# Mamba block followed by attention and a top-two mixture of experts

A Trainium2 kernel in Tile, and a series of changes to it. Each change is traced through the code, then its result is given.

The kernel runs a Mamba block over 4 × 1,024 tokens, then attention, then routing to 16 experts with 512 slots each. The steps after a scan, attention pieces and routing steps are Python generators that `piece` advances in turn, streams stopped at `yield USE` first and the others after them, so matmuls of one stream lie between the steps of another. A condition `mild > 0` chooses attention without row maxima, and `cmp.Else()` holds the version with them. Many work tiles in PSUM come from one-slot pools such as `bank` and `bank_z`, so each tile must be read before the next one is written. Tokens reach their expert through scatters into the DRAM tile `xin`, and Tile's tracked dependencies together with the explicit `wait_for` edges order those scatters against the loads in `experts`.

## The inputs

The reference program's inputs, by name, type and shape:

~~~text
L0_attn_x: float32 [4, 1024, 128]
L0_attn_in_proj_w: float32 [512, 128]
L0_attn_conv_w: float32 [256, 4]
L0_attn_conv_b: float32 [256]
L0_attn_x_proj_w: float32 [33, 256]
L0_attn_A_log: float32 [256, 16]
L0_attn_D_param: float32 [256]
L0_attn_dt_w: float32 [256, 1]
L0_attn_dt_b: float32 [256]
L0_attn_out_w: float32 [128, 256]
L0_attn_ln_g: float32 [256]
L0_attn_ln_b: float32 [256]
L0_ffn_ln1_w: float32 [128]
L0_ffn_ln1_b: float32 [128]
L0_ffn_q_w: float32 [128, 128]
L0_ffn_q_b: float32 [128]
L0_ffn_k_w: float32 [128, 128]
L0_ffn_k_b: float32 [128]
L0_ffn_v_w: float32 [128, 128]
L0_ffn_v_b: float32 [128]
L0_ffn_o_w: float32 [128, 128]
L0_ffn_o_b: float32 [128]
L0_ffn_ln2_w: float32 [128]
L0_ffn_ln2_b: float32 [128]
L0_ffn_router_w: float32 [128, 16]
L0_ffn_fc1_w: float32 [16, 128, 512]
L0_ffn_fc1_b: float32 [16, 512]
L0_ffn_fc2_w: float32 [16, 512, 128]
L0_ffn_fc2_b: float32 [16, 128]
~~~

## The kernel

This version passes the check below. Parts that the changes do not touch are left out, as marked.

~~~python
from collections import deque
from contextlib import ExitStack
from itertools import chain
from types import SimpleNamespace as Step
import concourse.bass as bass
import concourse.tile as tile
from concourse import mybir
from concourse._compat import with_exitstack
F32 = mybir.dt.float32
BF16 = mybir.dt.bfloat16
I32 = mybir.dt.int32
AF = mybir.ActivationFunctionType
ALU = mybir.AluOpType
AX = mybir.AxisListType
PSUM = bass.MemoryType.PSUM
DRAM = bass.MemoryType.DRAM
P = 128
B, L, D = 4, 1024, 128
T = B * L
NT = T // P
TPB = L // P
DI = 256
NC2 = DI // P
NS = 16
NTAP = 4
NI, NR = 4, 32
NG_S, NJ = NS // NI, P // NR
HL = L // 2
TPH = HL // P
H, HD = 16, 8
VW = H * (HD + 1) + 32 - HD - 1
GQ, HG = 2, 8
NG = 4
E, F = 16, 512
NFC = F // P
EARLY = 12
CAP = 2 * (-(-T // E))
NSLOT = E * CAP
LN_EPS = 1e-5
QSCALE = HD ** -0.5
KEEP = 1.0 - 0.2
F32_EPS = 1.1920928955078125e-07
BIG = 3.0e38
NPART, NPAIR = 3, 9
USE = 1
SCORE_MAX = 40.0
@with_exitstack
def mamba_then_moe_block_kernel(ctx: ExitStack, tc: tile.TileContext, a: dict, out: bass.AP):
    nc = tc.nc
    const = ctx.enter_context(tc.tile_pool(name="const", bufs=1))
    dram = ctx.enter_context(tc.tile_pool(name="dram", bufs=1, space=DRAM))
    def load(name, shape, src, pool=const):
        t = pool.tile(shape, F32, tag=name, name=name)
        nc.sync.dma_start(t, src)
        return t
    def load_columns(name, vec, n, pool=const):
        return load(name, [P, n], vec.rearrange("(n p) -> p n", p=P), pool)
    def load_rows(name, vec, n):
        return load(name, [P, n], vec.unsqueeze(0).partition_broadcast(P))
    mean_col = const.tile([P, 1], F32, tag="mean_col", name="mean_col")
    nc.vector.memset(mean_col, 1.0 / DI)
    one_col = const.tile([P, 1], F32, tag="one_col", name="one_col")
    nc.vector.memset(one_col, 1.0)
    neg_half = const.tile([P, TPB], F32, tag="neg_half", name="neg_half")
    nc.vector.memset(neg_half, -0.5)
    xin = dram.tile([NSLOT + 2 * T, D + 1], F32, tag="xin", name="xin")
    eout = dram.tile([3 * T + NSLOT, D], F32, tag="eout", name="eout")
    rest_d = dram.tile([T, D], F32, tag="rest_d", name="rest_d")
    x2_d = dram.tile([T, D], F32, tag="x2_d", name="x2_d")
    def to_tokens(dst, t0, src):
        n = src.shape[1]
        nc.sync.dma_start(dst[t0 * P : (t0 + n) * P, :].rearrange("(i p) d -> p i d", p=P), src)
    scan_done = []
    def clear_slots(ph):
        rows = 8
        p1 = ph.enter_context(tc.tile_pool(name="clear", bufs=1))
        clear = p1.tile([P, rows, D + 1], F32, tag="clear", name="clear")
        nc.gpsimd.memset(clear, 0.0)
        slot = p1.tile([P, NSLOT // P], I32, tag="clear_i", name="clear_i")
        nc.gpsimd.iota(slot, pattern=[[P * rows, NSLOT // (P * rows)], [1, rows]], base=2 * T, channel_multiplier=rows)
        for i in range(NSLOT // (P * rows)):
            yield
            nc.gpsimd.tensor_copy(clear[:, :, D], slot[:, i * rows : (i + 1) * rows])
            for dst, src in ((xin, clear), (eout, clear[:, :, 0:D])):
                if dst is xin or i < 2 * T // (P * rows):
                    sent = nc.sync.dma_start(
                        dst[i * P * rows : (i + 1) * P * rows, :].rearrange("(p r) d -> p r d", r=rows), src
                    )
                    wait_for(sent.ins, [scan_done[-1]] if scan_done else [])
    def scatter(dst, rows, src, group):
        ins = nc.gpsimd.indirect_dma_start(
            out=dst[:, :], out_offset=bass.IndirectOffsetOnAxis(ap=rows, axis=0), in_=src, in_offset=None
        ).ins
        if group is None:
            return ins
        if group[1]:
            first = group[1][0]
            tc.declare_no_dep(ins, group=group[0], keep=[first], reason="rows of a group are all different")
            wait_for(ins, [first])
        tc.add_to_no_dep_group(group[0], ins)
        group[1].append(ins)
        return ins
    def wait_for(ins, others):
        for other in others:
            tc.add_manual_dep(
                ins, other.name,
                mybir.DependencyInfo(mybir.DependencyClass.Sync, mybir.DependencyReason.DATA),
                reason="all rows are written",
            )
    def inv_std(pool, var, n, tag):
        ve = pool.tile([P, n], F32, tag=tag + "_ve", name=tag + "_ve")
        nc.vector.tensor_scalar(ve, var, LN_EPS, None, ALU.add)
        r = pool.tile([P, n], F32, tag=tag + "_rs", name=tag + "_rs")
        nc.gpsimd.tensor_tensor(r, ve, neg_half[:, :n], ALU.pow)
        return r
    def normalise(*args):
        for _ in normalise_in_pieces(*args):
            pass
    def normalise_in_pieces(pool, src, dst, n, tag):
        mv = statistics(pool, src, n, tag)
        r = inv_std(pool, mv[:, :, 1], n, tag)
        yield USE
        apply_norm(src, dst, mv, r, n)
    def statistics(pool, src, n, tag):
        st = pool.tile([P, n, 6], F32, tag=tag + "_st", name=tag + "_st")
        mv = pool.tile([P, n, 2], F32, tag=tag + "_mv", name=tag + "_mv")
        for i in range(n):
            nc.vector.bn_stats(st[:, i, :], src[:, i, :])
            nc.vector.bn_aggr(mv[:, i, :], st[:, i, :])
        return mv
    def apply_norm(src, dst, mv, r, n):
        for i in range(n):
            nc.vector.tensor_scalar(
                dst[:, i, :], src[:, i, :], mv[:, i, 0:1], r[:, i : i + 1], ALU.subtract, ALU.mult
            )
# ... lines 136 to 142 left out
    with ExitStack() as ph:
        p1 = ph.enter_context(tc.tile_pool(name="bnd", bufs=1))
        ps = ph.enter_context(tc.tile_pool(name="ps_bnd", bufs=1, space=PSUM))
        wq_pad = load("wq", [P, GQ, P], a["q_w_pad"], p1)
        wk_pad = load("wk", [P, GQ, P], a["k_w_pad"], p1)
        pn = ps.tile([P, 2, 2, GQ], F32, tag="pn", name="pn")
        for s, w in enumerate((wq_pad, wk_pad)):
            sqw = p1.tile([P, GQ, P], F32, tag=f"sqw{s}", name=f"sqw{s}")
# ... lines 151 to 155 left out
        half = p1.tile([P, 2 * GQ], F32, tag="half", name="half")
        nc.vector.memset(half, 0.5)
        nrm = p1.tile([P, 2, GQ], F32, tag="nrm", name="nrm")
# ... lines 159 to 162 left out
        off = p1.tile([P, 2, GQ], F32, tag="off", name="off")
        for s, t in enumerate((qb_pad, kb_pad)):
            nc.vector.tensor_tensor(off[:, s, :], pn[:, 1, s, :], t, ALU.add)
        neg = p1.tile([P, 2, GQ], F32, tag="neg", name="neg")
# ... lines 167 to 169 left out
        prod = p1.tile([P, GQ], F32, tag="prod", name="prod")
        nc.vector.tensor_tensor(prod, nrm[:, 0, :], nrm[:, 1, :], ALU.mult)
        pb = ps.tile([1, GQ, HG], F32, tag="pb", name="pbound")
        for g in range(GQ):
            nc.tensor.matmul(pb[:, g, :], lhsT=prod[:, g : g + 1], rhs=head_rows, start=True, stop=True)
        most = p1.tile([1, 1], F32, tag="most", name="most")
        nc.vector.tensor_reduce(most, pb.rearrange("p g h -> p (g h)"), AX.X, ALU.max)
        nc.vector.tensor_scalar(most, most, SCORE_MAX / QSCALE, None, ALU.is_lt)
        mild_i = const.tile([1, 1], I32, tag="mild", name="mild")
# ... lines 179 to 181 left out
    per_channel = {
        k: [[dram.tile([DI, HL], F32, tag=f"{k}_d{b}{hf}", name=f"{k}_d{b}{hf}") for hf in range(2)] for b in range(B)]
        for k in ("xb", "sz", "dt", "u")
    }
    bc_d = [
        [dram.tile([2, NG_S, NI, HL], F32, tag=f"bc_d{b}{hf}", name=f"bc_d{b}{hf}") for hf in range(2)]
        for b in range(B)
    ]
    def fronts(ph):
        wts = ph.enter_context(tc.tile_pool(name="front_w", bufs=1, side="right"))
        f1 = ph.enter_context(tc.tile_pool(name="front1", bufs=1, side="right"))
        ps_f = ph.enter_context(tc.tile_pool(name="ps_front", bufs=2, space=PSUM, side="right"))
        def two_banks(name):
            return ps_f.tile([P, L], F32, tag="ps_f", name=name)
        w_in = load("w_in", [P, 2 * DI], a["in_proj_wT"], wts)
        conv_w = f1.tile([P, L], F32, tag="proj", name="conv_w").rearrange("p (d k) -> p d k", k=NTAP)
# ... lines 198 to 202 left out
        w_tap = wts.tile([P, NTAP, DI], F32, tag="w_tap", name="w_tap")
        for k in range(NTAP):
            nc.vector.tensor_tensor(w_tap[:, k, :], w_in[:, 0:DI], conv_w[:, :, k], ALU.mult)
        def front(b, hfs):
            n, c0 = HL * len(hfs), HL * hfs[0]
            xT = f1.tile([P, L + NTAP - 1], F32, tag="xT", name="xT")
# ... lines 209 to 214 left out
            xb = f1.tile([P, NC2, L], F32, tag="xb", name="xb")[:, :, :n]
            sz = f1.tile([P, NC2, L], F32, tag="sz", name="sz")[:, :, :n]
# ... lines 217 to 234 left out
            proj = f1.tile([P, L], F32, tag="proj", name="proj")[:, :n]
# ... lines 236 to 244 left out
            dt = f1.tile([P, NC2, L], F32, tag="dt", name="dt")[:, :, :n]
            tmp = f1.tile([P, NC2, L], F32, tag="tmp", name="dt_tmp")[:, :, :n]
# ... lines 247 to 257 left out
            u = f1.tile([P, NC2, L], F32, tag="tmp", name="u")[:, :, :n]
# ... lines 259 to 265 left out
    def norm_pools(ph, side):
        return (
            ph.enter_context(tc.tile_pool(name="norm_w", bufs=1, side=side)),
            ph.enter_context(tc.tile_pool(name="norm2", bufs=2, side=side)),
            ph.enter_context(tc.tile_pool(name="x1_rows", bufs=4, side=side)),
        )
    def scans(ph, pools, on_loads, on_scans, on_half, spare_bank=lambda: None):
        wts = ph.enter_context(tc.tile_pool(name="ssm_w", bufs=1))
        norm_w, n2, x1_pool = pools
        s2 = ph.enter_context(tc.tile_pool(name="scan2", bufs=2))
        s3 = ph.enter_context(tc.tile_pool(name="scan3", bufs=3))
        s6 = ph.enter_context(tc.tile_pool(name="scan6", bufs=6))
        ps_y = ph.enter_context(tc.tile_pool(name="ps_y", bufs=1, space=PSUM))
        a_all = wts.tile([P, DI // NR, NS], F32, tag="a_all", name="a_all")
# ... lines 280 to 286 left out
        carry = wts.tile([P, NC2, NG_S, NJ], F32, tag="carry", name="carry")
        ln_g = load_columns("ln_g", a["ln_g"], NC2, norm_w)
        ln_b = load_columns("ln_b", a["ln_b"], NC2, norm_w)
        sel = wts.tile([P, NR], F32, tag="sel", name="sel")
        nc.vector.tensor_reduce(sel, ident.rearrange("p (r i) -> p r i", i=NI), AX.X, ALU.add)
        own = wts.tile([P, NI], F32, tag="own", name="own")
# ... lines 293 to 295 left out
        a_own = wts.tile([P, DI // NR, NG_S, NI], F32, tag="a_own", name="a_own")
# ... lines 297 to 300 left out
        a_neg = wts.tile([P, DI // NR, NG_S], F32, tag="a_neg", name="a_neg")
        nc.vector.tensor_reduce(a_neg, a_own, AX.X, ALU.add)
        w_out_b = norm_w.tile([P, NC2, D], F32, tag="w_out_b", name="w_out_b")
        for c in range(NC2):
            nc.vector.tensor_scalar(w_out_b[:, c, :], w_out[:, c, :], ln_b[:, c : c + 1], None, ALU.mult)
        def half_of_scans(b, hf):
            bt, ct = [], []
            def spread_states(s, ts, name):
                t = s6.tile([P, HL], F32, tag=name, name=name)
                nc.sync.dma_start(t, bc_d[b][hf][s, len(ts)].unsqueeze(0).to_broadcast([NR, NI, HL]))
                ts.append(t)
            y = n2.tile([P, NC2, HL], F32, tag="y", name="y")
            for m in range(NC2):
                dt = s2.tile([P, NJ, HL], F32, tag="dt_sp", name="dt_sp")
                u = s2.tile([P, NJ, HL], F32, tag="u_sp", name="u_sp")
# ... lines 316 to 330 left out
                else:
                    sz = n2.tile([P, NC2, HL], F32, tag="sz_s", name="sz_s")
                    nc.sync.dma_start(sz, per_channel["sz"][b][hf].rearrange("(c p) t -> p c t", p=P))
                    r = x1_pool.tile([P, TPH, D], F32, tag="x1", name="x1")
                    row = b * L + hf * HL
                    nc.sync.dma_start(r, a["x"][row : row + HL, :].rearrange("(i p) d -> p i d", p=P))
                    last = sz, r
                    on_loads(shifted(sz, r))
                py = ps_y.tile([P, HL], F32, tag="py", name="py")
                for g in range(NG_S):
                    yield Step(b=b, hf=hf, m=m, g=g, dt=dt, u=u, bt=bt[g], ct=ct[g], py=py, y=y, last=last if m else None)
        def project(name, sz, w):
            pt = bank(name)
            for i in range(TPH):
                for c in range(NC2):
                    nc.tensor.matmul(
                        pt[:, i * P : (i + 1) * P], lhsT=sz[:, c, i * P : (i + 1) * P], rhs=w[:, c, :],
                        start=(c == 0), stop=(c == NC2 - 1),
                    )
            return pt
        def shifted(sz, r):
            pb2 = project("pb2", sz, w_out_b)
            yield USE
            nc.vector.tensor_tensor(r, r, pb2.rearrange("p (i d) -> p i d", d=D), ALU.add)
            yield
        def after_scans(b, hf, y, sz, r):
            yield
            sqs = []
            other = spare_bank()
            for cs in ((0, 1),) if other else ((0,), (1,)):
                pts = {c: (other if c and other else bank)("pt_yc") for c in cs}
                for m in range(NC2):
                    for c in cs:
                        nc.tensor.matmul(
                            pts[c], lhsT=center[:, int(m != c), :], rhs=y[:, m, :],
                            start=(m == 0), stop=(m == NC2 - 1),
                        )
                yield USE
                for c in cs:
                    nc.vector.scalar_tensor_tensor(
                        sz[:, c, :], pts[c], ln_g[:, c : c + 1], sz[:, c, :], ALU.mult, ALU.mult
                    )
                for c in cs:
                    sq = n2.tile([P, HL], F32, tag="sq", name="sq")
                    nc.scalar.activation(sq, pts[c], AF.Square)
                    sqs.append(sq)
                yield
            pv = bank("pv")
            for i in range(TPH):
                for c in range(NC2):
                    nc.tensor.matmul(
                        pv[:, i : i + 1], lhsT=sqs[c][:, i * P : (i + 1) * P], rhs=mean_col,
                        start=(c == 0), stop=(c == NC2 - 1),
                    )
            yield USE
            rs = inv_std(n2, pv[:, 0:TPH], TPH, "ssm")
            yield
            pa = project("pa", sz, w_out)
            yield USE
            for i in range(TPH):
                nc.vector.scalar_tensor_tensor(
                    r[:, i, :], pa[:, i * P : (i + 1) * P], rs[:, i : i + 1], r[:, i, :], ALU.mult, ALU.add
                )
            mv = statistics(n2, r, TPH, "lnx")
            ve = n2.tile([P, 2, TPH], F32, tag="lnx_ve", name="lnx_ve")
            nc.vector.tensor_scalar(ve[:, 0, :], mv[:, :, 1], LN_EPS, None, ALU.add)
            nc.vector.tensor_scalar(ve[:, 1, :], mv[:, :, 1], 1.0 + LN_EPS, LN_EPS * LN_EPS, ALU.mult, ALU.add)
            inv = n2.tile([P, 2, TPH], F32, tag="lnx_rs", name="lnx_rs")
            nc.gpsimd.tensor_tensor(
                inv.rearrange("p k i -> p (k i)"), ve.rearrange("p k i -> p (k i)"), neg_half[:, : 2 * TPH], ALU.pow
            )
            yield USE
            yield from on_half(b, hf, r, lambda dst, k: apply_norm(r, dst, mv, inv[:, k, :], TPH))
        def four(t):
            return t.unsqueeze(1).to_broadcast([P, NJ, HL])
        def begin(s):
            s.h = s3.tile([P, NJ, HL], F32, tag="h", name="h")
            nc.vector.tensor_tensor(s.h, s.u, four(s.bt), ALU.mult)
            s.da = [s6.tile([P, HL], F32, tag="da", name="da") for _ in range(NJ)]
            for jl in range(NJ):
                j = NJ * s.m + jl
                nc.scalar.activation(s.da[jl], s.dt[:, jl, :], AF.Exp, scale=a_neg[:, j, s.g : s.g + 1])
# ... lines 413 to 420 left out
        def gather(s):
            nc.vector.tensor_tensor(s.h, s.h, four(s.ct), ALU.mult)
        def sums(s):
            for jl in range(NJ):
                nc.tensor.matmul(
                    s.py[jl * NR : (jl + 1) * NR, :], lhsT=sel, rhs=s.h[:, jl, :],
                    start=(s.g == 0), stop=(s.g == NG_S - 1),
                )
        def add_d(s):
            if s.g == NG_S - 1:
                nc.vector.scalar_tensor_tensor(
                    s.y[:, s.m, :], s.y[:, s.m, :], d_par[:, s.m : s.m + 1], s.py, ALU.mult, ALU.add
                )
                if s.m == NC2 - 1:
                    on_scans(after_scans(s.b, s.hf, s.y, *s.last))
# ... lines 436 to 472 left out
    parts = ctx.enter_context(tc.tile_pool(name="parts", bufs=2, space=DRAM))
    route = ctx.enter_context(tc.tile_pool(name="route", bufs=1))
    lg = route.tile([P, NT, E], F32, tag="lg", name="lg")
    def attention_weights(wts):
        wq = wts.tile([P, P], F32, tag="wq", name="wq")
        wk = wts.tile([P, P], F32, tag="wk", name="wk")
# ... lines 479 to 483 left out
        qb = wts.tile([P, 1], F32, tag="qb", name="qb")
        kb = wts.tile([P, 1], F32, tag="kb", name="kb")
# ... lines 486 to 490 left out
        sel_f = wts.tile([P, NG, D], F32, tag="wo", name="sel_f")[0 : NPART * H]
# ... lines 492 to 496 left out
        sel_b = wts.tile([NPART * H, NG, P], BF16, tag="sel_b", name="sel_b")
        nc.vector.tensor_copy(sel_b, sel_f)
        wo = load("wo", [P, NG, D], a["o_w_pad"].rearrange("g p e -> p g e"), wts)
        identb = wts.tile([P, P], BF16, tag="identb", name="identb")
        nc.vector.tensor_copy(identb, ident)
        mask_k = wts.tile([P, P], BF16, tag="mask_k", name="mask_k")
# ... lines 503 to 508 left out
    def attention(ph, weights, last_bank):
        wq, wk, qb, kb, wv, wo, wr, vb, ob, sel_b, identb, mask_k = weights
        p1 = ph.enter_context(tc.tile_pool(name="fat1", bufs=1, side="right"))
        p4 = ph.enter_context(tc.tile_pool(name="fat4", bufs=4, side="right"))
        p5 = ph.enter_context(tc.tile_pool(name="fat5", bufs=6, side="right"))
        p6 = ph.enter_context(tc.tile_pool(name="fat6", bufs=6, side="right"))
        ps_s = ph.enter_context(tc.tile_pool(name="fps_s", bufs=2, space=PSUM, side="right"))
        ps_av = ph.enter_context(tc.tile_pool(name="fps_av", bufs=1, space=PSUM, side="right"))
        def inputs(b, hf, x1, norm, made):
            if hf == 0:
                stacked = {
                    n: parts.tile([H, HD, NPAIR, L], BF16, tag=n + "_parts", name=n + "_parts") for n in ("k", "q")
                }
                made[b] = stacked, []
            stacked, vps = made[b]
            xh = p1.tile([P, 4, D], F32, tag="tok", name="xh")
            norm(xh, 1)
            yield
            pt = bank("pt_xn")
            for i in range(4):
                nc.tensor.transpose(pt[:, i * P : (i + 1) * P], xh[:, i, :], ident)
            xnT = p1.tile([P, 512], F32, tag="xnT", name="xnT")
            yield USE
            nc.scalar.activation(xnT, pt, AF.Identity, bias=ln1_b, scale=ln1_w)
            norm(x1, 0)
            yield
            def to_parts(n, i, t):
                pairs = slice(NPART * i, NPART * i + NPART) if n == "q" else slice(i, NPAIR, NPART)
                nc.sync.dma_start(
                    stacked[n][:, :, pairs, hf * 512 : (hf + 1) * 512].rearrange("h d r t -> (h d) r t"),
                    t.unsqueeze(1).to_broadcast([P, NPART, 512]),
                )
            for n, w, bias in (("k", wk, kb), ("q", wq, qb)):
                pq = bank("pq")
                nc.tensor.matmul(pq, lhsT=w, rhs=xnT, start=True, stop=True)
                hi = p1.tile([P, 512], BF16, tag="hi", name="hi")
                nc.scalar.activation(hi, pq, AF.Identity, bias=bias)
                to_parts(n, 0, hi)
                yield USE
                rest = p1.tile([P, 512], F32, tag="rest", name="rest")
                nc.vector.scalar_tensor_tensor(rest, pq, bias, hi, ALU.add, ALU.subtract)
                mid = p1.tile([P, 512], BF16, tag="mid", name="mid")
                nc.scalar.copy(mid, rest)
                to_parts(n, 1, mid)
                yield
                if n == "q":
                    pv = bank("pv")
                    for i in range(4):
                        nc.tensor.matmul(
                            pv[:, i * P : (i + 1) * P], lhsT=xnT[:, i * P : (i + 1) * P], rhs=wv, start=True, stop=True
                        )
                yield USE
                lo = p1.tile([P, 512], BF16, tag="lo", name="lo")
                nc.vector.tensor_tensor(lo, rest, mid, ALU.subtract)
                to_parts(n, 2, lo)
                if n == "k":
                    yield
            vp = p4.tile([P, 4, VW], F32, tag="vp", name="vp")
            nc.gpsimd.memset(vp, 1.0)
            nc.vector.tensor_tensor(
                vp[:, :, 0 : H * (HD + 1)].rearrange("p i (h d) -> p i h d", d=HD + 1)[:, :, :, 0:HD],
                pv.rearrange("p (i h d) -> p i h d", h=H, d=HD),
                vb.rearrange("p (h d) -> p h d", d=HD).unsqueeze(1).to_broadcast([P, 4, H, HD]), ALU.add,
            )
            vps.append(vp)
            yield
        def k_half(e, g, kh):
            ts = []
            for jp in range(2):
                h0 = 4 * g + 2 * jp
                t = p6.tile([NPAIR * HD, 2, HL], BF16, tag="kst", name="kst")
                nc.sync.dma_start(
                    t, e.stacked["k"][h0 : h0 + 2, :, :, kh * HL : (kh + 1) * HL].rearrange("h d r t -> (d r) h t")
                )
                ts.append(t)
            return ts
        def q_half(e, g):
            ts = []
            for jp in range(2):
                h0 = 4 * g + 2 * jp
                t = p4.tile([NPAIR * HD, 2, HL], BF16, tag="qst", name="qst")
                nc.sync.dma_start(
                    t, e.stacked["q"][h0 : h0 + 2, :, :, e.qt * HL : (e.qt + 1) * HL].rearrange("h d r t -> (d r) h t")
                )
                ts.append(t)
            return ts
        def stream(todo, then, rows):
            loaded = {}
            while True:
# ... lines 598 to 602 left out
                e.sums = parts.tile([H, HL], F32, tag="sums", name="sums")
                e.inv = parts.tile([NPART, H, HL], BF16, tag="inv", name="inv")
                avs = []
                for g in range(NG):
# ... lines 607 to 611 left out
                    av = ps_av.tile([P, HL], F32, tag="av", name="av")
                    def scores(ki, jp):
# ... lines 614 to 616 left out
                        pst = ps_s.tile([P, 2, HL], F32, tag="ps_s", name="pst")
# ... lines 618 to 627 left out
                        pr = p4.tile([P, 2, HL], F32, tag="pr", name="pr")
# ... lines 629 to 658 left out
                    t = p5.tile([P, HL], F32, tag="avs", name="avs")
# ... lines 660 to 670 left out
        def rest_of_half(e, avs, rows):
            yield
            rd = p1.tile([P, 64], F32, tag="hid", name="rd")
# ... lines 674 to 678 left out
            rs = p1.tile([P, NPART, 64], BF16, tag="rs", name="rs")
# ... lines 680 to 685 left out
            ih = p1.tile([NPART * H, 512], BF16, tag="hid", name="ih")
# ... lines 687 to 696 left out
            po = bank_z("po")
            for g in range(NG):
                nc.tensor.matmul(po, lhsT=wo[:, g, :], rhs=avs[g], start=(g == 0), stop=(g == NG - 1))
            del held[0:NG]
            yield from tokens_of_half(e, po, rows)
        def group_of_last(e, g, t, rows):
            yield
            if g == 0:
                e.sel = p1.tile([P, NG, 32], F32, tag="xnT", name="sel_sum")
                nc.vector.tensor_copy(
                    e.sel, ident.rearrange("p (j r) -> p j r", r=32)[:, :, HD : HD + 1].to_broadcast([P, NG, 32])
                )
                e.po = last_bank("po")
            pr2 = bank_z("pr2")
            nc.tensor.matmul(pr2, lhsT=e.sel.rearrange("p j r -> p (j r)"), rhs=t, start=True, stop=True)
            yield USE
            rd = p1.tile([P, HL], F32, tag="rest", name="rd_all")
            nc.vector.reciprocal(rd, pr2)
            nc.vector.tensor_tensor(t, t, rd, ALU.mult)
            yield
            nc.tensor.matmul(e.po, lhsT=wo[:, g, :], rhs=t, start=(g == 0), stop=(g == NG - 1))
            if g == NG - 1:
                yield from tokens_of_half(e, e.po, rows)
        def tokens_of_half(e, po, rows):
            poT = p1.tile([P, 512], F32, tag="poT", name="poT")
            nc.scalar.activation(poT, po, AF.Identity, bias=ob)
            yield
            pt = bank_z("pt_po")
            for i in range(4):
                nc.tensor.transpose(pt[:, i * P : (i + 1) * P], poT[:, i * P : (i + 1) * P], ident)
            yield USE
            t0 = e.b * TPB + e.qt * TPH
            hid = p1.tile([P, 4, D], F32, tag="hid", name="hid")
            left = e.x1
            nc.vector.tensor_tensor(hid, pt.rearrange("p (i d) -> p i d", d=D), left, ALU.add)
            x2 = p1.tile([P, 4, D], F32, tag="tok", name="x2")
            to = x2 if rows.xrow is None else rows.xrow[:, t0 : t0 + 4, 0:D]
            yield from normalise_in_pieces(p1, hid, to, 4, "ln2")
            nc.vector.tensor_tensor(left, left, hid, ALU.add)
            to_tokens(rest_d, t0, left)
            if to is x2:
                to_tokens(x2_d, t0, x2)
                rows.stored = t0 + 4
            yield
            pt = bank_z("pt_x2")
            for i in range(4):
                nc.tensor.transpose(pt[:, i * P : (i + 1) * P], to[:, i, :], ident)
            x2T = p1.tile([P, 512], F32, tag="poT", name="x2T")
            nc.scalar.activation(x2T, pt, AF.Identity, bias=ln2_b, scale=ln2_w)
            yield
            pl = bank_z("pl")
            for i in range(4):
                nc.tensor.matmul(
                    pl[:, i * E : (i + 1) * E], lhsT=x2T[:, i * P : (i + 1) * P], rhs=wr,
                    start=True, stop=True,
                )
            yield USE
            nc.vector.tensor_copy(
                lg[:, t0 : t0 + 4, :], pl[:, : 4 * E].rearrange("p (i e) -> p i e", e=E)
            )
        return inputs, stream
    def attention_with_maxima(ph):
        wts = ph.enter_context(tc.tile_pool(name="att_w", bufs=1))
        p1 = ph.enter_context(tc.tile_pool(name="att1", bufs=1))
        p2 = ph.enter_context(tc.tile_pool(name="att2", bufs=2))
        p3 = ph.enter_context(tc.tile_pool(name="att3", bufs=3))
        ps_s = ph.enter_context(tc.tile_pool(name="ps_s", bufs=2, space=PSUM))
        ps_av = ph.enter_context(tc.tile_pool(name="ps_av", bufs=1, space=PSUM))
        ps = ph.enter_context(tc.tile_pool(name="ps_att", bufs=3, space=PSUM))
        def bank(name):
            return ps.tile([P, 512], F32, tag="ps", name=name)
        keep = ph.enter_context(tc.tile_pool(name="keep", bufs=1))
        x1 = keep.tile([P, NT, D], F32, tag="x1_all", name="x1_all")
        nc.sync.dma_start(x1, rest_d.rearrange("(i p) d -> p i d", p=P))
        xt2 = keep.tile([P, NT, D], F32, tag="xt2", name="xt2")
# ... lines 772 to 781 left out
        identb = wts.tile([P, P], BF16, tag="identb", name="identb")
        nc.vector.tensor_copy(identb, ident)
        mask_q = wts.tile([P, P], BF16, tag="mask_q", name="mask_q")
        mask_k = wts.tile([P, P], BF16, tag="mask_k", name="mask_k")
# ... lines 786 to 791 left out
        for b in range(B):
            xh = p1.tile([P, TPB, D], F32, tag="xh", name="xh")
            normalise(p2, x1[:, b * TPB : (b + 1) * TPB, :], xh, TPB, "ln1")
            xnT = p1.tile([P, L], F32, tag="xnT", name="xnT")
# ... lines 796 to 802 left out
            vp = p1.tile([P, TPB, H, 32], F32, tag="vp", name="vp")
# ... lines 804 to 819 left out
            xo = p1.tile([P, TPB, D], F32, tag="xh", name="xo")
# ... lines 821 to 823 left out
            avs = [p1.tile([P, NG, 512], F32, tag=f"avs{qt}", name=f"avs{qt}") for qt in range(2)]
            for gq in range(GQ):
                qT = p2.tile([P, L], F32, tag="qT", name="qT")
                kT = p1.tile([P, L], F32, tag="kT", name="kT")
                km = p2.tile([P, HG, L], F32, tag="km", name="km")
# ... lines 829 to 838 left out
                for hf in range(2):
                    pt = bank("pt_nm")
                    for qi in range(4 * hf, 4 * hf + 4):
                        nk = (qi + 1) * P
                        nm = p2.tile([P, HG, 16], F32, tag="nm", name="nm")
                        nc.gpsimd.memset(nm, 0.0)
                        per = 2 - hf
                        for j0 in range(0, HG, per):
                            pm = ps_s.tile([P, 2, 512], F32, tag="ps_s", name="pm")
# ... lines 848 to 869 left out
                for qt in range(2):
                    nkb = 4 * (qt + 1)
                    for ga in range(HG // 4):
                        g = gq * (HG // 4) + ga
                        av = ps_av.tile([P, 512], F32, tag="av", name="av")
                        for j0 in (0, 2):
                            for ki in range(nkb):
# ... lines 877 to 879 left out
                                pst = ps_s.tile([P, 2, 512], F32, tag="ps_s", name="pst")
# ... lines 881 to 890 left out
                                pr = p3.tile([P, 2, 512], F32, tag="pr", name="pr")
# ... lines 892 to 899 left out
            for qt in range(2):
# ... lines 901 to 905 left out
                rd = p2.tile([H, 512], F32, tag="rd", name="rd")
# ... lines 907 to 920 left out
                hid = p2.tile([P, 4, D], F32, tag="hid", name="hid")
# ... lines 922 to 932 left out
                x2T = p2.tile([P, 512], F32, tag="x2T", name="x2T")
# ... lines 934 to 945 left out
    gates = [route.tile([P, NT], F32, tag=f"gate{i}", name=f"gate{i}") for i in range(2)]
    def routing(ph, bank):
        p1 = ph.enter_context(tc.tile_pool(name="rt1", bufs=1))
        keep = ph.enter_context(tc.tile_pool(name="rt_keep", bufs=1))
        def tt(o, x, y, op):
            nc.vector.tensor_tensor(o, x, y, op)
        def per_token(name):
            return keep.tile([P, NT], F32, tag=name, name=name)
        tri = load("tri", [P, P], a["c_tri"], keep)
        ones = keep.tile([P, P], F32, tag="ones", name="ones")
        nc.vector.memset(ones, 1.0)
        iota_i = keep.tile([P, E], I32, tag="iota_i", name="iota_i")
        nc.gpsimd.iota(iota_i, pattern=[[1, E]], base=-E, channel_multiplier=0)
        iota_e = keep.tile([P, E], F32, tag="iota_e", name="iota_e")
        nc.vector.tensor_copy(iota_e, iota_i)
        token_i = keep.tile([P, NT], I32, tag="token_i", name="token_i")
# ... lines 962 to 964 left out
        xrow = keep.tile([P, NT, D + 1], F32, tag="xrow", name="xrow")
        nc.vector.tensor_copy(xrow[:, :, D], token)
        second = keep.tile([P, NT, E], F32, tag="second", name="second")
        at2, p2, place2 = per_token("at2"), per_token("p2"), per_token("place2")
        put = [keep.tile([P, NT], I32, tag=f"put{i}", name=f"put{i}") for i in range(2)]
        totals, sent = [None, None], []
        behind = keep.tile([P, E, CAP // P], F32, tag="behind", name="behind")
        def limit(t0, n):
            ts = slice(t0, t0 + n)
            full = p1.tile([P, n, E], F32, tag="full", name="full")
            tt(full, second[:, ts, :], totals[0].unsqueeze(1).to_broadcast([P, n, E]), ALU.mult)
            ok = p1.tile([P, n], F32, tag="ok2", name="ok2")
            nc.vector.tensor_reduce(ok, full, AX.X, ALU.add)
            tt(ok, ok, place2[:, ts], ALU.add)
            nc.vector.tensor_scalar(ok, ok, float(CAP), None, ALU.is_lt)
            tt(gates[1][:, ts], p2[:, ts], ok, ALU.mult)
            return ok
        def send(t0, n, later=None):
            ts = slice(t0, t0 + n)
            x = lg[:, ts, :]
            def full(name):
                return p1.tile([P, n, E], F32, tag=name, name=name)
            def one(name):
                return p1.tile([P, n], F32, tag=name, name=name)
            def over_e(t):
                return t.unsqueeze(2).to_broadcast([P, n, E])
# ... lines 991 to 999 left out
            def places(m, i, name):
# ... lines 1001 to 1004 left out
                tot = p1.tile([P, E, n], F32, tag="tot", name="tot")
                nc.vector.tensor_copy(tot, ptot.rearrange("p (t e) -> p e t", e=E))
                upto = p1.tile([P, E, n], F32, tag="upto", name="upto")
# ... lines 1008 to 1024 left out
                total = keep.tile([P, E], F32, tag=f"total{i}_{t0}", name=f"total{i}")
# ... lines 1026 to 1028 left out
            def to(i, slot, ok):
                alt = one("alt")
                nc.vector.tensor_scalar(alt, token[:, ts], float(NSLOT + i * T), None, ALU.add)
                tt(slot, slot, alt, ALU.subtract)
                tt(slot, slot, ok, ALU.mult)
                tt(slot, slot, alt, ALU.add)
                nc.vector.tensor_copy(put[i][:, ts], slot)
            same_e = p1.tile([P, E, n], F32, tag="same_e", name="same_e")
# ... lines 1037 to 1073 left out
            if later is None:
                pos_i = p1.tile([P, CAP // P], I32, tag="pos_i", name="pos_i")
                nc.gpsimd.iota(pos_i, pattern=[[P, CAP // P]], base=0, channel_multiplier=1)
                pos = p1.tile([P, CAP // P], F32, tag="pos", name="pos")
# ... lines 1078 to 1081 left out
                )
                nc.vector.tensor_scalar(behind, behind, float(T), None, ALU.mult)
            def transfers(group, earlier):
                for i in (1, 0):
                    for t in range(t0, t0 + n):
                        ins = scatter(xin, put[i][:, t : t + 1], xrow[:, t, :], group)
                        if group and len(group[1]) == 1:
                            wait_for(ins, earlier)
                        yield
            group = (f"sent{t0}", []) if t0 or later is None else None
            pieces = transfers(group, sent[-1] if sent else [])
            if group:
                sent.append(group[1])
            if later is None:
                yield from pieces
            else:
                later(pieces)
        def all_sent(early):
            if early:
                limit(0, early)
            den = per_token("den")
            tt(den, gates[0], gates[1], ALU.add)
            nc.vector.tensor_scalar(den, den, F32_EPS, None, ALU.max)
            nc.vector.reciprocal(den, den)
            nc.vector.tensor_scalar(den, den, KEEP, None, ALU.mult)
            for i in range(2):
                tt(gates[i], gates[i], den, ALU.mult)
        return xrow, send, all_sent, (behind, sent)
    def expert_weights(ph):
        p1 = ph.enter_context(tc.tile_pool(name="moe_w", bufs=1))
        b1 = p1.tile([P, E * NFC], F32, tag="b1", name="b1")
        b2 = p1.tile([P, E, D], F32, tag="b2", name="b2")
        w1, w2 = [], []
        def more(pool, n):
            for e in range(len(w1), len(w1) + n):
                w1.append(pool.tile([P, F], F32, tag=f"w1_{e}", name="w1"))
                tc.keep_in_program_order(nc.sync.dma_start(w1[e], a["fc1_w"][e]))
                w2.append(pool.tile([P, NFC, D], F32, tag=f"w2_{e}", name="w2"))
                tc.keep_in_program_order(
                    nc.sync.dma_start(w2[e], a["fc2_w"][e].rearrange("(c p) d -> p c d", p=P))
                )
                if e == 0:
                    nc.sync.dma_start(b1, a["fc1_b"].rearrange("e (c p) -> p (e c)", p=P))
                    nc.sync.dma_start(b2, a["fc2_b"].unsqueeze(0).partition_broadcast(P))
                yield
        return more(p1, EARLY), (b1, b2, w1, w2, more)
    def experts(ph, weights, behind, sent, all_sent):
        b1, b2, w1, w2, more = weights
        p1 = ph.enter_context(tc.tile_pool(name="moe1", bufs=1))
        p2 = ph.enter_context(tc.tile_pool(name="moe2", bufs=2))
        p3 = ph.enter_context(tc.tile_pool(name="moe3", bufs=3))
        p4 = ph.enter_context(tc.tile_pool(name="moe4", bufs=4))
        ps_t = ph.enter_context(tc.tile_pool(name="ps_t", bufs=2, space=PSUM))
        ps_h = ph.enter_context(tc.tile_pool(name="ps_h", bufs=4, space=PSUM))
        ps_o = ph.enter_context(tc.tile_pool(name="ps_o", bufs=2, space=PSUM))
        made = ("made", [])
        for e in range(E):
            xe = p3.tile([P, CAP // P, D + 1], F32, tag="xe", name="xe")
            read = nc.sync.dma_start(xe, xin[e * CAP : (e + 1) * CAP, :].rearrange("(i p) d -> p i d", p=P))
            wait_for(read.ins, sent[-1])
            to_f = p3.tile([P, CAP // P], F32, tag="to_f", name="to_f")
            nc.vector.tensor_tensor(to_f, xe[:, :, D], behind[:, e, :], ALU.add)
            to = p4.tile([P, CAP // P], I32, tag="to", name="to")
            nc.vector.tensor_copy(to, to_f)
            pt = ps_t.tile([P, CAP], F32, tag="pt", name="pt_xe")
            for i in range(CAP // P):
                nc.tensor.transpose(pt[:, i * P : (i + 1) * P], xe[:, i, 0:D], ident)
            xeT = p2.tile([P, CAP], F32, tag="xeT", name="xeT")
            nc.vector.tensor_scalar(xeT, pt, ln2_w, ln2_b, ALU.mult, ALU.add)
            hT = p2.tile([P, NFC, CAP], F32, tag="hT", name="hT")
            for c in range(NFC):
                phh = ps_h.tile([P, CAP], F32, tag="ph", name="ph")
# ... lines 1154 to 1157 left out
            po = ps_o.tile([P, CAP // P, D], F32, tag="po", name="po_e")
# ... lines 1159 to 1164 left out
            eo = p4.tile([P, CAP // P, D], F32, tag="eo", name="eo")
# ... lines 1166 to 1175 left out
        x1 = p1.tile([P, NT, D], F32, tag="x1", name="x1")
        nc.sync.dma_start(x1, rest_d.rearrange("(i p) d -> p i d", p=P))
        for t0 in range(0, NT, 4):
            s = p3.tile([P, 4, D], F32, tag="s", name="s")
            for k in range(2):
                r = p3.tile([P, 4, D], F32, tag=f"got{k}", name=f"got{k}")
                read = (nc.sync, nc.scalar)[k].dma_start(
                    r, eout[k * T + t0 * P : k * T + (t0 + 4) * P, :].rearrange("(i p) d -> p i d", p=P)
                )
                wait_for(read.ins, made[1])
                for i in range(4):
                    nc.vector.scalar_tensor_tensor(
# ... lines 1188 to 1190 left out
            o = p3.tile([P, 4, D], F32, tag="o", name="o")
            normalise(p3, s, o, 4, "lno")
            nc.sync.dma_start(out[t0 * P : (t0 + 4) * P, :].rearrange("(i p) d -> p i d", p=P), o)
    def work_banks(ph, of=""):
        ps = ph.enter_context(tc.tile_pool(name="ps_work" + of, bufs=1, space=PSUM, side="right"))
        return lambda name: ps.tile([P, 512], F32, tag="ps", name=name)
    with tc.If(mild > 0) as cmp:
        with ExitStack() as late:
            with ExitStack() as ph:
                bank, bank_z = work_banks(ph), work_banks(ph, "_z")
                pools = norm_pools(ph, "right")
                fat_w = ph.enter_context(tc.tile_pool(name="fat_w", bufs=1, side="right"))
                pinned = {mybir.EngineType.PE, mybir.EngineType.DVE}
                before, after, aside, loads, sending, late_loads, middle = (deque() for _ in range(7))
                def piece():
                    for at in (USE, None):
                        for s in (late_loads, before, after, aside, loads, sending):
                            advance(s, at)
                        if at == USE:
                            next(attend)
                comes = {}
                def on_loads(pieces):
                    def wait():
                        for _ in range(8):
                            yield
                        before.append(pieces)
                    if made:
                        late_loads.append(wait())
                    else:
                        before.append(pieces)
                def spare_bank():
                    return None if comes.get(id(after)) == USE else bank_z
                def advance(stream, at):
                    while stream and comes.get(id(stream)) == at:
                        try:
                            comes[id(stream)] = next(stream[0])
                            break
                        except StopIteration:
                            stream.popleft()
                            comes[id(stream)] = None
                made = {}
                finished = []
                def counted(rest):
                    yield from rest
                    finished.append(rest)
                rows = Step(xrow=None, stored=0)
                def on_half(b, hf, x1, norm):
                    yield from attention_inputs(b, hf, x1, norm, made)
                    stacked, vps = made[b]
                    middle.append(Step(b=b, qt=hf, x1=x1, stacked=stacked, vps=vps, last=(b, hf) == (B - 1, 1)))
                with ExitStack() as ssm:
# ... lines 1242 to 1256 left out
                    last_bank = lambda name: ps_last.tile([P, HL], F32, tag="last", name=name)
# ... lines 1258 to 1265 left out
                ps_last = ph.enter_context(tc.tile_pool(name="ps_last", bufs=1, space=PSUM, side="right"))
                xrow, send, all_sent, (behind, sent) = routing(late, lambda name: (last_bank if before else bank)(name))
                weight_loads, moe_w = expert_weights(late)
                rows.xrow = xrow
                def send_early(t0, n):
                    m = min(rows.stored - t0, n)
                    if m > 0:
                        nc.sync.dma_start(
                            xrow[:, t0 : t0 + m, 0:D],
                            x2_d[t0 * P : (t0 + m) * P, :].rearrange("(i p) d -> p i d", p=P),
                        )
                    yield
                    yield from send(t0, n, sending.append)
# ... lines 1279 to 1289 left out
    with cmp.Else():
        scan_done.clear()
        with ExitStack() as ph:
            bank = work_banks(ph)
            drain = lambda pieces: deque(pieces, maxlen=0)
            def store_half(b, hf, x1, norm):
                norm(x1, 0)
                to_tokens(rest_d, b * TPB + hf * TPH, x1)
                yield
# ... lines 1299 to 1332 left out
    def spread(w, n, ahead=0.0):
        hg = H // n
        out = np.zeros(w.shape[:-1] + (n, hg, P // hg), np.float32)
        out[..., :HD] = w.reshape(w.shape[:-1] + (n, hg, HD))
        out[..., HD] = ahead
        return out.reshape(w.shape[:-1] + (n, P))
    def pad(w, axis):
        out = np.zeros([P if i == axis else n for i, n in enumerate(w.shape)], np.float32)
        out[tuple(slice(n) for n in w.shape)] = w
        return out
# ... lines 1343 to 1356 left out
def kernel(**inputs):
# ... lines 1358 to 1362 left out
    aps = {
        k[3:-5]: nc.dram_tensor(k, v.shape, mybir.dt.from_np(v.dtype), kind="ExternalInput").ap()
        for k, v in arrays.items()
    }
    out = nc.dram_tensor("out_0_dram", (T, D), F32, kind="ExternalOutput").ap()
# ... lines 1368 to 1372 left out
~~~

## The check

Each version is built for the chip and then run in the instruction-level simulator with its race detector on. The run must end, and the outputs must be finite and agree with the reference within bounds. A version can fail by a data race (a PSUM bank conflict among them), a semaphore race, a deadlock, NaN or inf, wrong values, a read of memory that it has not written, or a refusal by the build. The simulator fills memory that was never written with NaN and refuses most reads of bytes that still belong to an earlier tile. Tile gives a tile its slot at its first write; tiles of one tag take their slots in the order in which the code first writes them, while other ready work may be reordered; a deadlock over slots is found when the kernel is built.

## Change 1, to the kernel above

~~~diff
--- before.py
+++ after.py
@@ -92,14 +92,13 @@
             out=dst[:, :], out_offset=bass.IndirectOffsetOnAxis(ap=rows, axis=0), in_=src, in_offset=None
         ).ins
         if group is None:
-            return ins
+            return
         if group[1]:
             first = group[1][0]
             tc.declare_no_dep(ins, group=group[0], keep=[first], reason="rows of a group are all different")
             wait_for(ins, [first])
         tc.add_to_no_dep_group(group[0], ins)
         group[1].append(ins)
-        return ins
     def wait_for(ins, others):
         for other in others:
             tc.add_manual_dep(
@@ -967,7 +966,7 @@
         second = keep.tile([P, NT, E], F32, tag="second", name="second")
         at2, p2, place2 = per_token("at2"), per_token("p2"), per_token("place2")
         put = [keep.tile([P, NT], I32, tag=f"put{i}", name=f"put{i}") for i in range(2)]
-        totals, sent = [None, None], []
+        totals, sent = [None, None], ("sent", [])
         behind = keep.tile([P, E, CAP // P], F32, tag="behind", name="behind")
         def limit(t0, n):
             ts = slice(t0, t0 + n)
@@ -1081,21 +1080,15 @@
                     totals[0].unsqueeze(2).to_broadcast([P, E, CAP // P]), ALU.is_ge,
                 )
                 nc.vector.tensor_scalar(behind, behind, float(T), None, ALU.mult)
-            def transfers(group, earlier):
+            def transfers(group):
                 for i in (1, 0):
                     for t in range(t0, t0 + n):
-                        ins = scatter(xin, put[i][:, t : t + 1], xrow[:, t, :], group)
-                        if group and len(group[1]) == 1:
-                            wait_for(ins, earlier)
+                        scatter(xin, put[i][:, t : t + 1], xrow[:, t, :], group)
                         yield
-            group = (f"sent{t0}", []) if t0 or later is None else None
-            pieces = transfers(group, sent[-1] if sent else [])
-            if group:
-                sent.append(group[1])
             if later is None:
-                yield from pieces
+                yield from transfers(sent)
             else:
-                later(pieces)
+                later(transfers(None))
         def all_sent(early):
             if early:
                 limit(0, early)
@@ -1106,7 +1099,7 @@
             nc.vector.tensor_scalar(den, den, KEEP, None, ALU.mult)
             for i in range(2):
                 tt(gates[i], gates[i], den, ALU.mult)
-        return xrow, send, all_sent, (behind, sent)
+        return xrow, send, all_sent, (behind, sent[1])
     def expert_weights(ph):
         p1 = ph.enter_context(tc.tile_pool(name="moe_w", bufs=1))
         b1 = p1.tile([P, E * NFC], F32, tag="b1", name="b1")
@@ -1138,7 +1131,7 @@
         for e in range(E):
             xe = p3.tile([P, CAP // P, D + 1], F32, tag="xe", name="xe")
             read = nc.sync.dma_start(xe, xin[e * CAP : (e + 1) * CAP, :].rearrange("(i p) d -> p i d", p=P))
-            wait_for(read.ins, sent[-1])
+            wait_for(read.ins, sent)
             to_f = p3.tile([P, CAP // P], F32, tag="to_f", name="to_f")
             nc.vector.tensor_tensor(to_f, xe[:, :, D], behind[:, e, :], ALU.add)
             to = p4.tile([P, CAP // P], I32, tag="to", name="to")
~~~

The change gives each early block's scatters into `xin` no group, puts only the final block's scatters in one group `("sent", [])`, and drops the explicit waits between blocks. Two things are to be checked: whether the first scatter of that group is ordered after every ungrouped scatter and clear of `xin`, and whether the waits on `sent` in `experts` cover all rows that each `xe` load reads.

`scatter` names `out=dst[:, :]`, all 16,384 rows of `xin`, so Tile sees each scatter overlap every other one and the 8 clearing writes of 1,024 rows. With `group is None` it returns ahead of `tc.declare_no_dep`, and those edges stay. For the first scatter of `("sent", [])` the list `group[1]` is empty, so that call is skipped again and its edges to the earlier scatters and clears stay too. Later members keep `first` and get `wait_for(ins, [first])`, which puts them behind the same writes. Only members lose edges to each other, and their rows are all different.

`routing` returns `sent[1]`, the list object that `group[1].append(ins)` fills, and `wait_for(read.ins, sent)` goes through it. A load of `xe` takes 512 rows of `xin`. Each row comes from a clear or an ungrouped scatter, both complete before `first` starts, or from a member that is waited for by name. Every row is written and settled when it is read.

Verdict: it passes the check.

Result: the version passed the check.

## Change 2, to the kernel above

~~~diff
--- before.py
+++ after.py
@@ -335,25 +335,23 @@
                     row = b * L + hf * HL
                     nc.sync.dma_start(r, a["x"][row : row + HL, :].rearrange("(i p) d -> p i d", p=P))
                     last = sz, r
-                    on_loads(shifted(sz, r))
                 py = ps_y.tile([P, HL], F32, tag="py", name="py")
                 for g in range(NG_S):
                     yield Step(b=b, hf=hf, m=m, g=g, dt=dt, u=u, bt=bt[g], ct=ct[g], py=py, y=y, last=last if m else None)
-        def project(name, sz, w):
-            pt = bank(name)
-            for i in range(TPH):
-                for c in range(NC2):
-                    nc.tensor.matmul(
-                        pt[:, i * P : (i + 1) * P], lhsT=sz[:, c, i * P : (i + 1) * P], rhs=w[:, c, :],
-                        start=(c == 0), stop=(c == NC2 - 1),
-                    )
-            return pt
-        def shifted(sz, r):
-            pb2 = project("pb2", sz, w_out_b)
+        def after_scans(b, hf, y, sz, r):
+            def project(name, w):
+                pt = bank(name)
+                for i in range(TPH):
+                    for c in range(NC2):
+                        nc.tensor.matmul(
+                            pt[:, i * P : (i + 1) * P], lhsT=sz[:, c, i * P : (i + 1) * P], rhs=w[:, c, :],
+                            start=(c == 0), stop=(c == NC2 - 1),
+                        )
+                return pt
+            yield
+            pb2 = project("pb2", w_out_b)
             yield USE
             nc.vector.tensor_tensor(r, r, pb2.rearrange("p (i d) -> p i d", d=D), ALU.add)
-            yield
-        def after_scans(b, hf, y, sz, r):
             yield
             sqs = []
             other = spare_bank()
@@ -385,7 +383,7 @@
             yield USE
             rs = inv_std(n2, pv[:, 0:TPH], TPH, "ssm")
             yield
-            pa = project("pa", sz, w_out)
+            pa = project("pa", w_out)
             yield USE
             for i in range(TPH):
                 nc.vector.scalar_tensor_tensor(
~~~

The change removes the `shifted` stream and computes `pb2` at the start of `after_scans`, where it is added to `r` before the centring matmuls. Two things are to be checked: whether `sz` still holds its loaded values when the `pb2` matmuls read it, and whether each `bank` tile has its last reader ahead of the next stream's first write to that slot.

A DMA in `half_of_scans` fills `sz`, and `last = sz, r` hands it on. In `after_scans` the eight matmuls (4 × 2) of `project("pb2", w_out_b)` read it, and the `scalar_tensor_tensor` calls that write `sz[:, c, :]` come later in the same generator. Tile orders the DMA before the matmuls and their reads before the overwrite. The slot of tag `sz_s` stays taken, since `project("pa", w_out)` reads the tile further down. So `pb2` uses the loaded values.

`bank` has one slot. `pb2` is read by the add into `r`, `pt_yc` by the multiply and the `AF.Square`, `pv` by the add in `inv_std`, `pa` by the sums into `r`. Each of these readers precedes the next `bank` call of the generator. `advance` stays with `stream[0]` until it is exhausted, so the next generator of `before` starts with `pa` and the later tiles of `inputs` read, and under `mild > 0` `routing` takes `bank` only when `before` is empty. Every tile's last reader is ahead of the next writer.

Verdict: it passes the check.

Result: the version passed the check.

## Change 3, on top of change 1

~~~diff
--- before.py
+++ after.py
@@ -516,7 +516,7 @@
         def inputs(b, hf, x1, norm, made):
             if hf == 0:
                 stacked = {
-                    n: parts.tile([H, HD, NPAIR, L], BF16, tag=n + "_parts", name=n + "_parts") for n in ("k", "q")
+                    n: parts.tile([H, NPAIR, HD, L], BF16, tag=n + "_parts", name=n + "_parts") for n in ("k", "q")
                 }
                 made[b] = stacked, []
             stacked, vps = made[b]
@@ -531,24 +531,16 @@
             nc.scalar.activation(xnT, pt, AF.Identity, bias=ln1_b, scale=ln1_w)
             norm(x1, 0)
             yield
-            def to_parts(n, i, t):
-                pairs = slice(NPART * i, NPART * i + NPART) if n == "q" else slice(i, NPAIR, NPART)
-                nc.sync.dma_start(
-                    stacked[n][:, :, pairs, hf * 512 : (hf + 1) * 512].rearrange("h d r t -> (h d) r t"),
-                    t.unsqueeze(1).to_broadcast([P, NPART, 512]),
-                )
             for n, w, bias in (("k", wk, kb), ("q", wq, qb)):
                 pq = bank("pq")
                 nc.tensor.matmul(pq, lhsT=w, rhs=xnT, start=True, stop=True)
                 hi = p1.tile([P, 512], BF16, tag="hi", name="hi")
                 nc.scalar.activation(hi, pq, AF.Identity, bias=bias)
-                to_parts(n, 0, hi)
                 yield USE
                 rest = p1.tile([P, 512], F32, tag="rest", name="rest")
                 nc.vector.scalar_tensor_tensor(rest, pq, bias, hi, ALU.add, ALU.subtract)
                 mid = p1.tile([P, 512], BF16, tag="mid", name="mid")
                 nc.scalar.copy(mid, rest)
-                to_parts(n, 1, mid)
                 yield
                 if n == "q":
                     pv = bank("pv")
@@ -559,7 +551,10 @@
                 yield USE
                 lo = p1.tile([P, 512], BF16, tag="lo", name="lo")
                 nc.vector.tensor_tensor(lo, rest, mid, ALU.subtract)
-                to_parts(n, 2, lo)
+                for i, t in enumerate((hi, mid, lo)):
+                    for k in range(NPART):
+                        r = NPART * i + k if n == "q" else NPART * k + i
+                        nc.sync.dma_start(stacked[n][:, r, :, hf * 512 : (hf + 1) * 512], t)
                 if n == "k":
                     yield
             vp = p4.tile([P, 4, VW], F32, tag="vp", name="vp")
~~~

The change swaps the pair and head-dimension axes of the `parts` tiles and replaces `to_parts` with nine separate DMAs per tensor, issued after `lo` is made. Two things are to be checked: whether each `[P, 512]` source matches its three-dimensional slice of `stacked[n]` in shape and element order, and whether the unchanged `rearrange` calls in `k_half` and `q_half` give both operands the same row order.

`stacked[n][:, r, :, hf * 512 : (hf + 1) * 512]` has shape [16, 8, 512], and its source is [128, 512]. Partition 8h + d of the tile is head h, dimension d, so both sides walk 65,536 elements in one order. `spread_states` already pairs a [128, 512] tile with a [32, 4, 512] pattern in a DMA. The source steps one partition in dimension 0. For `"q"` part i goes to pairs 3i + k, for `"k"` to 3k + i: each of the 9 pairs is written once. `hi`, `mid` and `lo` have one slot each, and their three DMAs are traced before the next tile of the tag is written.

`k_half` and `q_half` both apply `"h d r t -> (d r) h t"`. On the new axes the letter `d` names the 9 pairs and `r` the 8 dimensions, so row 8 · pair + dimension holds in both. That is 72 rows, as `NPAIR * HD` asks. The contraction over them pairs each query part with its key part, and the order of the terms is free.

Verdict: it passes the check.

Result: the version passed the check.
